# A change to a kernel

A Trainium2 kernel in raw Bass. Each change is traced through the code before it is run; then its result is given, and at the end why.

## The inputs

From the reference program:

~~~python
kernel_name = 'mk_flamingo_gated_d1_seqx_r8_9343a5'
~~~

The reference program's inputs, by name, type and shape:

~~~text
x: float32 [8, 128, 512]
ctx_4096: float32 [8, 128, 512]
mask_BxSxS2_ff1: float32 [8, 128, 128]
g_xattn: float32 [1]
g_ffn: float32 [1]
L0_xattn_wq: float32 [512, 4096]
L0_xattn_wk: float32 [512, 1024]
L0_xattn_wv: float32 [512, 1024]
L0_xattn_wo: float32 [4096, 512]
L0_ffn_W_gate: float32 [1376, 512]
L0_ffn_W_up: float32 [1376, 512]
L0_ffn_W_down: float32 [512, 1376]
~~~

## The kernel

This version passes the check below. Parts that the changes do not touch are left out, as marked.

~~~python
from contextlib import ExitStack
import concourse.bass as bass
from concourse import mybir
P = 128
F32 = mybir.dt.float32
F32R = mybir.dt.float32r
ALU = mybir.AluOpType
ACT = mybir.ActivationFunctionType
AX_X = mybir.AxisListType.X
LN_EPS = 1e-5
MASKED = -1e9
NO_BOUND = 3e38
WARM = 8
RING = 8
# ... lines 15 to 28 left out
):
    B, S, DM = x.shape
    KC = DM // P
    G = wk.shape[0]
    HPG = wo.shape[1]
    FC = w_ffn.shape[0]
    HALF = B // 2
    ROWS = HALF * S
    UNITS = G * B
# ... lines 38 to 44 left out
    def rope_units(g, b):
# ... lines 46 to 48 left out
        units = [(g + 1, half, 0)] if h == 0 else []
        return units + [(g + 1, half, 1 + h)]
    def late_weights(g, b):
# ... lines 52 to 55 left out
        if b >= 5 and g + 2 < G:
            return ([("k", g + 2, 0)] if b == 5 else []) + [("q", g + 2, b - 5)]
        if 1 <= b <= 5 and g == G - 1:
            return [[("gate", 0, 0), ("up", 0, 0), ("gate", 1, 0), ("up", 1, 0), ("down", 0, 0)][b - 1]]
        return []
    def step_weights(t):
# ... lines 62 to 77 stand in the diff
        def sem(name):
            return ctx.enter_context(nc.semaphore(name))
# ... lines 80 to 83 left out
        wq_hi = sb("wq_hi", [P, HPG, KC * P], F32R)
# ... lines 85 to 89 left out
        wo_hi = sb("wo_hi", [P, HPG, DM], F32R)
        wo_lo = sb("wo_lo", [P, HPG, DM], F32R)
        v_hi = sb("v_hi", [P, B, 2 * P], F32R)
        v_lo = sb("v_lo", [P, B, 2 * P], F32R)
        pt_hi = sb("pt_hi", [P, HPG * P], F32R)
        pt_lo = sb("pt_lo", [P, HPG * P], F32R)
        ot_hi = sb("ot_hi", [P, HPG * P], F32R)
        ot_lo = sb("ot_lo", [P, HPG * P], F32R)
        acc = sb("acc", [P, B, DM])
        raw = sb("raw", [P, RING, DM])
        q_rot = sb("q_rot", [P, 2, HPG, ROWS])
        k_rot = sb("k_rot", [P, 2, ROWS])
        bound = sb("bound", [P, B, S])
        tables = sb("tables", [P, 4, P])
        cos_q, sin_q, cos_k, sin_k = (tables[:, n, :] for n in range(4))
        idn = sb("idn", [P, P])
        swap = sb("swap", [P, ROWS])
        rope_c = sb("rope_c", [P, ROWS])
        rope_s = sb("rope_s", [P, ROWS])
        prob = sb("prob", [P, 2, HPG, P])
        rows = sb("rows", [P, 2, DM])
        nmax = sb("nmax", [P, 2, HPG])
        rsum = sb("rsum", [P, 2, HPG])
        rinv = sb("rinv", [P, 2, HPG])
        stats = sb("stats", [P, B, 6])
# ... lines 115 to 120 stand in the diff
        bank = [ctx.enter_context(nc.psum_tensor(f"bank{n}", [P, 512], F32)) for n in range(8)]
        ps_rope = [bank[0], bank[1]]
        ps_v_first = [bank[2], bank[7], bank[5], bank[6]]
        ps_v = bank[2]
# ... lines 125 to 134 stand in the diff
        fw_hi = [flat_hi[:, n * FW:(n + 1) * FW] for n in range(2)]
        fw_lo = [flat_lo[:, n * FW:(n + 1) * FW] for n in range(2)]
        silu = [rope_c, rope_s]
        hid = [prob[:, n, :, :].rearrange("p h k -> p (h k)") for n in range(2)]
        hid_hi = [pt_hi, ot_hi]
        hid_lo = [pt_lo, ot_lo]
        ident_in, tables_in, mask_in, gates_in = sem("ident_in"), sem("tables_in"), sem("mask_in"), sem("gates_in")
        x_in = [sem(f"x_in{b}") for b in range(B)]
        c_in = [sem(f"c_in{b}") for b in range(B)]
        w_in = [sem(f"w_in{n}") for n in range(RING)]
# ... lines 145 to 152 stand in the diff
        rope_done, swap_ok, cos_ok, sin_ok, rot_ok = (
            sem(n) for n in ("rope_done", "swap_ok", "cos_ok", "sin_ok", "rot_ok"))
        v_done, v_hi_ok, v_lo_ok = sem("v_done"), sem("v_hi_ok"), sem("v_lo_ok")
        s_done, s_bound_ok, s_max_ok, exp_ok, rinv_ok, prob_ok = (
            sem(n) for n in ("s_done", "s_bound_ok", "s_max_ok", "exp_ok", "rinv_ok", "prob_ok"))
        pt_done, pt_hi_ok, pt_lo_ok = sem("pt_done"), sem("pt_hi_ok"), sem("pt_lo_ok")
        o_done, ot_hi_ok, ot_lo_ok = sem("o_done"), sem("ot_hi_ok"), sem("ot_lo_ok")
        wo_done, acc_ok = sem("wo_done"), sem("acc_ok")
        gate_done, up_done, dn_done = sem("gate_done"), sem("up_done"), sem("dn_done")
        silu_ok, hid_ok, hid_hi_ok, hid_lo_ok, y_done, y_ok = (
            sem(n) for n in ("silu_ok", "hid_ok", "hid_hi_ok", "hid_lo_ok", "y_done", "y_ok"))
# ... lines 164 to 182 left out
        def weight(blk, hi):
# ... lines 184 to 189 left out
                return (wv_hi if hi else wv_lo)[:, 2 * m:2 * m + 2, :].rearrange("p k r -> p (k r)")
            if kind == "o":
# ... lines 192 to 197 stand in the diff
            def load_c(b):
                sp.dma_start(c_raw(b), ctx_t[b].rearrange("p k r -> p (k r)")).then_inc(c_in[b], 16)
            def load_x(b):
                sp.dma_start(acc[:, b, :], x[b]).then_inc(x_in[b], 16)
            def load_w(blk):
# ... lines 203 to 212 stand in the diff
                    of = wk[i]
                elif kind == "v":
                    of = wv[i, m]
                elif kind == "o":
                    of = wo[i, m]
                else:
                    of = w_ffn[i % FC, ("gate", "up", "down").index(kind)]
                sp.dma_start(raw[:, n % RING, :], of).then_inc(w_in[n % RING], 16)
            def store(b):
                sp.wait_ge(y_ok, b + 1)
                sp.dma_start(out[b], acc[:, b, :]).then_inc(out_stored, 16)
# ... lines 224 to 232 left out
            for b in range(HALF, B):
                load_c(b)
            sp.dma_start(tables[:, :, :], rope.rearrange("n p r -> p n r")).then_inc(tables_in, 16)
            for h in range(HPG):
                load_w(("q", 0, h))
            for b in range(HALF, B):
# ... lines 239 to 250 stand in the diff
            for t in range(STEPS):
                for blk in step_weights(t):
                    load_w(blk)
                if t == FC + 1:
                    for b in range(HALF):
                        store(b)
            for b in range(HALF, B):
                store(b)
            sp.wait_ge(out_stored, 16 * B)
        @block.tensor
        def _(pe):
            def product(out_ps, lhs, rhs, first=True, last=True):
                (lh, ll), (rh, rl) = lhs, rhs
                pe.matmul(out_ps, lh, rh, start=first, stop=False)
# ... lines 265 to 275 stand in the diff
                else:
                    pe.wait_ge(c_lo_ok, C_POOL.index(b) + 1)
            def keep_clock(products):
                for _ in range(products):
                    pe.matmul(bank[3][:, 0:P], idn[:, :], idn[:, :], start=True, stop=True)
            def transpose_x(b, ps):
                for k in range(KC):
# ... lines 283 to 296 stand in the diff
                if pair == 0:
                    context_ready(b)
# ... lines 299 to 301 left out
                    ps = ps_v_first[b % 4]
                else:
                    weights_ready(("v", pair, 1))
                    pe.wait_ge(v_lo_ok, n)
                    ps = ps_v
                for k in range(KC):
                    mm = product(ps[:, 0:2 * P], (part(c_hi, b)[:, k, :], part(c_lo, b)[:, k, :]),
                                 (wv_hi[:, k, :], wv_lo[:, k, :]), k == 0, k == KC - 1)
                mm.then_inc(v_done, 1)
            def project_rope(unit):
                g, half, j = unit
                n = rope_no[unit]
                if n >= 2:
                    pe.wait_ge(cos_ok, n - 1)
                if j == 0:
                    weights_ready(("k", g, 0))
                    w, act = (wk_hi[:, :], wk_lo[:, :]), (c_hi, c_lo)
                else:
                    weights_ready(("q", g, j - 1))
                    w, act = (wq_hi[:, j - 1, :], wq_lo[:, j - 1, :]), (xn_hi, xn_lo)
                for k in range(KC):
                    c = slice(k * P, (k + 1) * P)
                    mm = product(ps_rope[n % 2][:, :], (w[0][:, c], w[1][:, c]),
                                 (act[0][:, half, k, :], act[1][:, half, k, :]), k == 0, k == KC - 1)
                mm.then_inc(rope_done, 1)
            def scores(u):
                g, b = u // B, u % B
                half, r = b // HALF, slice((b % HALF) * P, (b % HALF + 1) * P)
                pe.wait_ge(rot_ok, rope_no[(g, half, HPG)] + 1)
                if u >= 2:
                    pe.wait_ge(exp_ok, u - 1)
                for h in range(HPG):
                    mm = pe.matmul(ps_s[u % 2][:, h * P:(h + 1) * P], q_rot[:, half, h, r], k_rot[:, half, r],
                                   start=True, stop=True)
                mm.then_inc(s_done, 1)
            def spread_probs(u):
                pe.wait_ge(prob_ok, u + 1)
                if u >= 1:
                    pe.wait_ge(pt_lo_ok, u)
                for h in range(HPG):
                    mm = pe.transpose(ps_pt[:, h * P:(h + 1) * P], prob[:, u % 2, h, :], idn[:, :])
                mm.then_inc(pt_done, 1)
            def weigh_values(u):
                g, b = u // B, u % B
                pe.wait_ge(pt_lo_ok, u + 1)
                pe.wait_ge(v_lo_ok, g // 2 * B + b + 1)
                if u >= 1:
                    pe.wait_ge(ot_lo_ok, u)
                product(ps_o[:, :], (v_hi[:, b, v_cols(g)], v_lo[:, b, v_cols(g)]),
                        (pt_hi[:, :], pt_lo[:, :])).then_inc(o_done, 1)
            def project_out(u):
                pe.wait_ge(ot_lo_ok, u + 1)
                if u >= 1:
                    pe.wait_ge(acc_ok, u)
                for h in range(HPG):
                    weights_ready(("o", u // B, h))
                    c = slice(h * P, (h + 1) * P)
                    product(ps_wo[:, :], (ot_hi[:, c], ot_lo[:, c]), (wo_hi[:, h, :], wo_lo[:, h, :]),
                            h == 0, h == HPG - 1).then_inc(wo_done, 1)
            def gate_or_up(t, kind, ps, done):
                weights_ready((kind, t, 0))
                half, at = t // FC, ("gate", "up").index(kind) * DM
                for k in range(KC):
                    c = slice(at + k * P, at + (k + 1) * P)
                    mm = product(ps[:, :], (fw_hi[t % 2][:, c], fw_lo[t % 2][:, c]),
                                 (xn_hi[:, half, k, :], xn_lo[:, half, k, :]), k == 0, k == KC - 1)
                mm.then_inc(done, 1)
            def gate(t):
                if t == 0 or t == FC:
                    pe.wait_ge(xn_lo_ok, B + HALF * (t // FC + 1))
                if t >= 2:
# ... lines 373 to 379 stand in the diff
                first, last = t % FC == 0, t % FC == FC - 1
                pe.wait_ge(hid_lo_ok, t + 1)
                weights_ready(("down", t, 0))
                if t == FC:
                    pe.wait_ge(y_ok, HALF)
# ... lines 385 to 394 stand in the diff
                    if last:
                        mm.then_inc(y_done, 1)
                    elif r == HALF - 1:
                        mm.then_inc(dn_done, 1)
# ... lines 399 to 402 left out
            project_rope((0, 0, 0))
            project_v(0, 4)
            project_v(0, 5)
            first_transpose_x(0)
# ... lines 407 to 415 stand in the diff
            first_transpose_x(4)
            first_transpose_x(5)
            project_rope((0, 0, 3))
            first_transpose_x(6)
            first_transpose_x(7)
            project_rope((0, 0, 4))
            pe.wait_ge(xn_lo_ok, B)
            project_rope((0, 1, 1))
            project_rope((0, 1, 2))
            pe.wait_ge(bound_ok, 1)
# ... lines 426 to 470 stand in the diff
            def split_c(b):
                act.wait_ge(c_in[b], 16)
                act.activation(part(c_hi, b), chunks(c_raw(b)), ACT.Copy).then_inc(c_hi_ok, 1)
            def split_w(blk):
                n = block_no[blk]
                kind, i, m = blk
                act.wait_ge(w_in[n % RING], 16 * (n // RING + 1))
# ... lines 478 to 485 left out
                elif kind in ("gate", "up", "down") and i < 2:
                    act.wait_ge(rope_done, rope_no[(G - 1, 1, 0)] + 1)
# ... lines 488 to 491 left out
                elif kind == "down":
                    if i - 2 == FC - 1:
                        act.wait_ge(y_done, HALF)
                    else:
                        act.wait_ge(dn_done, i - 1 if i - 2 < FC - 1 else i - 2)
                act.activation(weight(blk, True), raw[:, n % RING, :], ACT.Copy).then_inc(w_hi_ok, 1)
# ... lines 498 to 503 stand in the diff
                take_xn(b, B + b, ps_x_last[b])
            def swap_halves(unit):
                n = rope_no[unit]
                ps = ps_rope[n % 2]
                act.wait_ge(rope_done, n + 1)
                if n >= 1:
                    act.wait_ge(sin_ok, n)
                act.activation(swap[0:P // 2, :], ps[P // 2:P, :], ACT.Copy)
                act.activation(swap[P // 2:P, :], ps[0:P // 2, :], ACT.Copy).then_inc(swap_ok, 1)
            def take_v(pair, b):
                n = pair * B + b
                ps = ps_v_first[b % 4] if pair == 0 else ps_v
                act.wait_ge(v_done, n + 1)
                act.activation(v_hi[:, b, :], ps[:, 0:2 * P], ACT.Copy).then_inc(v_hi_ok, 1)
            def exponentials(u):
                act.wait_ge(s_max_ok, u + 1)
                for h in range(HPG):
                    e = act.activation(prob[:, u % 2, h, :], ps_s[u % 2][:, h * P:(h + 1) * P], ACT.Exp,
                                       bias=nmax[:, u % 2, h:h + 1], scale=-1.0, accum_out=rsum[:, u % 2, h:h + 1])
                e.then_inc(exp_ok, 1)
            def take_probs(u):
                act.wait_ge(pt_done, u + 1)
                act.activation(pt_hi[:, :], ps_pt[:, :], ACT.Copy).then_inc(pt_hi_ok, 1)
            def take_outputs(u):
                act.wait_ge(o_done, u + 1)
                act.activation(ot_hi[:, :], ps_o[:, :], ACT.Copy).then_inc(ot_hi_ok, 1)
            split_c(0)
            split_w(("v", 0, 0))
            split_w(("v", 0, 1))
            split_c(1)
            split_c(2)
            split_c(3)
            split_w(("k", 0, 0))
# ... lines 537 to 544 left out
            swap_halves((0, 0, 0))
            split_w(("q", 0, 0))
            take_v(0, 4)
            take_v(0, 5)
            first_xn(0)
            first_xn(1)
# ... lines 551 to 602 stand in the diff
                            exponentials(u + 3)
                        for unit in units:
# ... lines 605 to 625 stand in the diff
        @block.vector
        def _(dve):
            def sub(out_lo, whole, hi):
                return dve.tensor_tensor(out_lo, whole, f32(hi), ALU.subtract)
            def split_c(b):
                dve.wait_ge(c_hi_ok, b + 1)
                sub(part(c_lo, b), chunks(c_raw(b)), part(c_hi, b)).then_inc(c_lo_dve_ok, 1)
            def split_w(blk):
                n = block_no[blk]
                dve.wait_ge(w_hi_ok, n + 1)
                sub(weight(blk, False), raw[:, n % RING, :], weight(blk, True)).then_inc(w_lo_dve_ok, 1)
            def ln_stat(b, total):
                if total < B:
                    dve.wait_ge(x_in[b], 16)
                else:
                    dve.wait_ge(acc_ok, UNITS - B + b + 1)
                dve.bn_stats(stats[:, b, :], acc[:, b, :]).then_inc(ln_stats, 1)
            def ln_moments(b, total):
                dve.wait_ge(ln_stats, total + 1)
                dve.bn_aggr(meanvar[:, b, :], stats[:, b, :]).then_inc(ln_aggr, 1)
            def ln_add_eps(b0, b1, aggregated):
                dve.wait_ge(ln_aggr, aggregated)
                dve.tensor_scalar(vareps[:, b0:b1], meanvar[:, b0:b1, 1], LN_EPS, None, ALU.add).then_inc(ln_var, 1)
            def ln_row(b):
                dve.wait_ge(ln_rstd, b // HALF + 1)
                if b >= 2:
# ... lines 652 to 657 stand in the diff
                ln_add_eps(b, b + 1, B + b + 1)
            def split_xn(b, total, ps):
                dve.wait_ge(xn_hi_ok, total + 1)
                sub(part(xn_lo, b), chunks(ps[:, :]), part(xn_hi, b)).then_inc(xn_lo_ok, 1)
            def first_xn(b):
                split_xn(b, b, ps_x_first[b % 2])
            def last_xn(b):
                split_xn(b, B + b, ps_x_last[b])
            def rope_cos(unit):
                n = rope_no[unit]
                dve.wait_ge(swap_ok, n + 1)
                if n >= 1:
                    dve.wait_ge(rot_ok, n)
                dve.tensor_tensor(heads(rope_c[:, :]), heads(ps_rope[n % 2][:, :]),
                                  over_heads(cos_k if unit[2] == 0 else cos_q), ALU.mult).then_inc(cos_ok, 1)
            def rope_sin(unit):
                dve.tensor_tensor(heads(rope_s[:, :]), heads(swap[:, :]),
                                  over_heads(sin_k if unit[2] == 0 else sin_q), ALU.mult).then_inc(sin_ok, 1)
            def rotate(unit):
                rope_cos(unit)
                rope_sin(unit)
            def split_v(pair, b):
                n = pair * B + b
                ps = ps_v_first[b % 4] if pair == 0 else ps_v
                dve.wait_ge(v_hi_ok, n + 1)
                sub(v_lo[:, b, :], ps[:, 0:2 * P], v_hi[:, b, :]).then_inc(v_lo_ok, 1)
            def row_max(u):
                ps = ps_s[u % 2]
                dve.wait_ge(s_done, u + 1)
                dve.tensor_tensor(heads(ps[:, :]), heads(ps[:, :]), over_heads(bound[:, u % B, :]),
                                  ALU.max).then_inc(s_bound_ok, 1)
                dve.wait_ge(s_bound_ok, u + 1)
                dve.tensor_reduce(nmax[:, u % 2, :], heads(ps[:, :]), AX_X, ALU.min).then_inc(s_max_ok, 1)
            def invert_sums(u):
                dve.wait_ge(exp_ok, u + 1)
                dve.reciprocal(rinv[:, u % 2, :], rsum[:, u % 2, :]).then_inc(rinv_ok, 1)
            def split_probs(u):
                dve.wait_ge(pt_hi_ok, u + 1)
                sub(pt_lo[:, :], ps_pt[:, :], pt_hi[:, :]).then_inc(pt_lo_ok, 1)
            def split_outputs(u):
                dve.wait_ge(ot_hi_ok, u + 1)
                sub(ot_lo[:, :], ps_o[:, :], ot_hi[:, :]).then_inc(ot_lo_ok, 1)
            def add_out(u):
                dve.wait_ge(wo_done, HPG * (u + 1))
                b = u % B
                dve.scalar_tensor_tensor(out=acc[:, b, :], in0=ps_wo[:, :], scalar=gate_tanh[:, 0:1],
                                         in1=acc[:, b, :], op0=ALU.mult, op1=ALU.add).then_inc(acc_ok, 1)
            split_c(0)
            split_w(("v", 0, 0))
            split_w(("v", 0, 1))
            split_c(2)
            split_w(("k", 0, 0))
# ... lines 710 to 724 left out
            rotate((0, 0, 0))
            split_v(0, 4)
            split_v(0, 5)
            first_xn(0)
            first_xn(1)
            ln_row(2)
# ... lines 731 to 759 stand in the diff
            row_max(0)
            row_max(1)
            invert_sums(0)
# ... lines 763 to 796 stand in the diff
                    if units:
# ... lines 798 to 818 stand in the diff
                        dve.wait_ge(y_done, b + 1)
                        dve.scalar_tensor_tensor(out=acc[:, b, :], in0=ps_y[r][:, :], scalar=gate_tanh[:, 1:2],
                                                 in1=acc[:, b, :], op0=ALU.mult, op1=ALU.add).then_inc(y_ok, 1)
        @block.gpsimd
        def _(pool):
            def sub(out_lo, whole, hi):
                return pool.tensor_tensor(out_lo, whole, f32(hi), ALU.subtract)
            def split_c(b):
                pool.wait_ge(c_hi_ok, b + 1)
                sub(part(c_lo, b), chunks(c_raw(b)), part(c_hi, b)).then_inc(c_lo_ok, 1)
            def split_w(blk):
                n = block_no[blk]
                pool.wait_ge(w_hi_ok, n + 1)
                sub(weight(blk, False), raw[:, n % RING, :], weight(blk, True)).then_inc(w_lo_ok, 1)
            def ln_power(b0, b1, count):
                pool.wait_ge(ln_var, count)
                pool.tensor_tensor(rstd[:, b0:b1], vareps[:, b0:b1], minus_half[:, b0:b1],
                                   ALU.pow).then_inc(ln_rstd, 1)
            def ln_last(b):
                ln_power(b, b + 1, 2 + b + 1)
                pool.wait_ge(ln_rstd, 2 + b + 1)
                if b >= 2:
                    pool.wait_ge(xt_done, B + b - 1)
                pool.tensor_scalar(rows[:, b % 2, :], acc[:, b, :], meanvar[:, b, 0:1], rstd[:, b:b + 1],
                                   ALU.subtract, ALU.mult).then_inc(ln_rows_pool, 1)
            def rotate(unit):
                n = rope_no[unit]
                pool.wait_ge(cos_ok, n + 1)
                pool.wait_ge(sin_ok, n + 1)
                pool.tensor_tensor(rotated(unit), rope_c[:, :], rope_s[:, :], ALU.add).then_inc(rot_ok, 1)
            def normalise(u):
                pool.wait_ge(rinv_ok, u + 1)
                p4 = prob[:, u % 2, :, :]
                pool.tensor_tensor(p4, p4, rinv[:, u % 2, :].unsqueeze(2).broadcast_to([P, HPG, P]),
                                   ALU.mult).then_inc(prob_ok, 1)
            pool.memset(minus_half[:, :], -0.5).then_inc(half_ok, 1)
            pool.wait_ge(half_ok, 1)
# ... lines 856 to 858 left out
            ln_power(0, HALF, 1)
            split_c(6)
            split_c(7)
            rotate((0, 0, 0))
            for h in range(HPG):
                split_w(("q", 0, h))
            ln_power(HALF, B, 2)
# ... lines 866 to 901 stand in the diff
def rope_tables(n_rows, dim, np):
# ... lines 903 to 909 left out
def kernel(x, ctx_4096, mask_BxSxS2_ff1, g_xattn, g_ffn, L0_xattn_wq, L0_xattn_wk, L0_xattn_wv, L0_xattn_wo,
# ... lines 911 to 917 left out
    B, S, DM = x.shape
    KC, G = DM // P, wk.shape[1] // P
    HPG = wq.shape[1] // (G * P)
# ... lines 921 to 951 left out
~~~

## The check

Each version is built for the chip and then run in the instruction-level simulator with its race detector on. The run must end, and the outputs must be finite and agree with the reference within bounds. A version can fail by a data race, a semaphore race, a deadlock, NaN or inf, wrong values, a read of memory that it has not written, or a refusal by the build. The simulator fills memory that was never written with NaN and refuses most reads of bytes that still belong to an earlier tile.

## Change 1, to the kernel above

~~~diff
--- before.py
+++ after.py
@@ -62,16 +62,18 @@
         blocks = [("down", t + 1, 0)] if t + 1 < STEPS else []
         return blocks + ([("gate", t + 2, 0), ("up", t + 2, 0)] if t + 2 < STEPS else [])
     blocks = [("v", 0, 0), ("v", 0, 1), ("k", 0, 0)] + [("q", 0, h) for h in range(HPG)]
-    blocks += [("k", 1, 0)] + [("q", 1, h) for h in range(3)]
+    blocks += [("o", 0, h) for h in range(HPG)] + [("k", 1, 0)] + [("q", 1, h) for h in range(3)]
     for g in range(G):
-        blocks += [("o", g, h) for h in range(HPG)]
+        if g >= 1:
+            blocks += [("o", g, h) for h in range(HPG)]
         for b in range(B):
             blocks += late_weights(g, b)
     for t in range(STEPS):
         blocks += step_weights(t)
     block_no = {blk: n for n, blk in enumerate(blocks)}
     assert len(block_no) == len(blocks)
-    DVE_BLOCKS = 3
+    dve_blocks = [("v", 0, 0), ("v", 0, 1), ("k", 0, 0)] + [("o", g, h) for g in (0, G - 1) for h in range(HPG)]
+    pool_blocks = [blk for blk in blocks if blk not in dve_blocks]
     with ExitStack() as ctx:
         def sb(name, shape, dt=F32):
             return ctx.enter_context(nc.sbuf_tensor(name, shape, dt))
@@ -115,6 +117,7 @@
         meanvar = sb("meanvar", [P, B, 2])
         vareps = sb("vareps", [P, B])
         rstd = sb("rstd", [P, B])
+        shift = sb("shift", [P, B])
         minus_half = sb("minus_half", [P, B])
         gate_in = sb("gate_in", [P, 2])
         gate_tanh = sb("gate_tanh", [P, 2])
@@ -125,10 +128,10 @@
         ps_s = [bank[3], bank[7]]
         ps_pt, ps_o, ps_wo = bank[4], bank[5], bank[6]
         ps_x_first = [bank[4], bank[3]]
-        ps_x_last = [bank[0], bank[1], bank[0], bank[1], bank[7], bank[3], bank[4], bank[3]]
+        ps_x_last = [bank[0], bank[1], bank[0], bank[1], bank[3], bank[4], bank[7], bank[2]]
         ps_gate = [bank[0], bank[1]]
         ps_up = [bank[2], bank[7]]
-        ps_y = [bank[5], bank[6], bank[4], bank[3]]
+        ps_y = [bank[5], bank[6], bank[3], bank[4]]
         FW = 3 * DM
         flat_hi = c_hi[:, :, :, :].rearrange("p a k r -> p (a k r)")
         flat_lo = c_lo[:, :, :, :].rearrange("p a k r -> p (a k r)")
@@ -145,8 +148,9 @@
         out_stored = sem("out_stored")
         w_hi_ok, w_lo_ok, w_lo_dve_ok = sem("w_hi_ok"), sem("w_lo_ok"), sem("w_lo_dve_ok")
         c_hi_ok, c_lo_ok, c_lo_dve_ok = sem("c_hi_ok"), sem("c_lo_ok"), sem("c_lo_dve_ok")
-        ln_stats, ln_aggr, ln_var, ln_rstd, ln_rows, ln_rows_pool = (
-            sem(n) for n in ("ln_stats", "ln_aggr", "ln_var", "ln_rstd", "ln_rows", "ln_rows_pool"))
+        ln_stats, ln_aggr, ln_var, ln_rstd, ln_shift, ln_rows, ln_rows_act, ln_rows_pool = (
+            sem(n) for n in ("ln_stats", "ln_aggr", "ln_var", "ln_rstd", "ln_shift", "ln_rows", "ln_rows_act",
+                             "ln_rows_pool"))
         half_ok = sem("half_ok")
         xt_done, xn_hi_ok, xn_lo_ok = sem("xt_done"), sem("xn_hi_ok"), sem("xn_lo_ok")
         bound_cmp, bound_ok, tanh_ok = sem("bound_cmp"), sem("bound_ok"), sem("tanh_ok")
@@ -192,6 +196,10 @@
                 return (wo_hi if hi else wo_lo)[:, m, :]
             at = ("gate", "up", "down").index(kind) * DM
             return (fw_hi if hi else fw_lo)[n % 2][:, at:at + DM]
+        def weight_split(blk):
+            if blk in dve_blocks:
+                return w_lo_dve_ok, dve_blocks.index(blk) + 1
+            return w_lo_ok, pool_blocks.index(blk) + 1
         block = ctx.enter_context(nc.Block())
         @block.sync
         def _(sp):
@@ -203,10 +211,7 @@
                 n = block_no[blk]
                 kind, i, m = blk
                 if n >= RING:
-                    if n - RING < DVE_BLOCKS:
-                        sp.wait_ge(w_lo_dve_ok, n - RING + 1)
-                    else:
-                        sp.wait_ge(w_lo_ok, n - RING - DVE_BLOCKS + 1)
+                    sp.wait_ge(*weight_split(blocks[n - RING]))
                 if kind == "q":
                     of = wq[i, m]
                 elif kind == "k":
@@ -239,12 +244,15 @@
                 load_x(b)
             sp.dma_start(bound[:, :, :], mask).then_inc(mask_in, 16)
             sp.dma_start(gate_in[:, :], gates).then_inc(gates_in, 16)
+            for h in range(HPG):
+                load_w(("o", 0, h))
             load_w(("k", 1, 0))
             for h in range(3):
                 load_w(("q", 1, h))
             for g in range(G):
-                for h in range(HPG):
-                    load_w(("o", g, h))
+                if g >= 1:
+                    for h in range(HPG):
+                        load_w(("o", g, h))
                 for b in range(B):
                     for blk in late_weights(g, b):
                         load_w(blk)
@@ -265,11 +273,7 @@
                 pe.matmul(out_ps, lh, rl, start=False, stop=False)
                 return pe.matmul(out_ps, ll, rh, start=False, stop=last)
             def weights_ready(blk):
-                n = block_no[blk]
-                if n < DVE_BLOCKS:
-                    pe.wait_ge(w_lo_dve_ok, n + 1)
-                else:
-                    pe.wait_ge(w_lo_ok, n - DVE_BLOCKS + 1)
+                pe.wait_ge(*weight_split(blk))
             def context_ready(b):
                 if b in C_DVE:
                     pe.wait_ge(c_lo_dve_ok, C_DVE.index(b) + 1)
@@ -283,14 +287,19 @@
                     mm = pe.transpose(ps[:, k * P:(k + 1) * P], rows[:, b % 2, k * P:(k + 1) * P], idn[:, :])
                 mm.then_inc(xt_done, 1)
             def first_transpose_x(b):
-                pe.wait_ge(ln_rows, b + 1)
+                if b < HALF:
+                    pe.wait_ge(ln_rows, b + 1)
+                else:
+                    pe.wait_ge(ln_rows_act, b - HALF + 1)
                 if b >= 2:
                     pe.wait_ge(xn_lo_ok, b - 1)
                 transpose_x(b, ps_x_first[b % 2])
             def last_transpose_x(b):
                 pe.wait_ge(ln_rows_pool, b + 1)
-                if b >= 2:
+                if b in (2, 3):
                     pe.wait_ge(xn_lo_ok, B + b - 1)
+                elif b in (6, 7):
+                    pe.wait_ge(hid_ok, b - 4)
                 transpose_x(b, ps_x_last[b])
             def project_v(pair, b):
                 n = pair * B + b
@@ -373,7 +382,9 @@
                     pe.wait_ge(silu_ok, t - 1)
                 gate_or_up(t, "gate", ps_gate[t % 2], gate_done)
             def up(t):
-                if t >= 2:
+                if t in (3, 4):
+                    pe.wait_ge(xn_lo_ok, B + t + 4)
+                elif t >= 2:
                     pe.wait_ge(hid_ok, t - 1)
                 gate_or_up(t, "up", ps_up[t % 2], up_done)
             def down(t):
@@ -385,10 +396,8 @@
                 for r in range(HALF):
                     if t == 0 and r == 1:
                         pe.wait_ge(acc_ok, UNITS)
-                    if t == 0 and r == 2:
-                        pe.wait_ge(xn_lo_ok, 2 * B - 1)
-                    if t == 0 and r == 3:
-                        pe.wait_ge(xn_lo_ok, 2 * B)
+                    if t == 0 and r >= 2:
+                        pe.wait_ge(xn_lo_ok, B + r + 3)
                     c = slice(r * P, (r + 1) * P)
                     mm = product(ps_y[r][:, :], (hid_hi[t % 2][:, c], hid_lo[t % 2][:, c]),
                                  (fw_hi[t % 2][:, 2 * DM:], fw_lo[t % 2][:, 2 * DM:]), first, last)
@@ -407,9 +416,9 @@
             first_transpose_x(1)
             project_v(0, 6)
             project_v(0, 7)
+            project_rope((0, 1, 0))
             first_transpose_x(2)
             first_transpose_x(3)
-            project_rope((0, 1, 0))
             pe.wait_ge(xn_lo_ok, HALF)
             project_rope((0, 0, 1))
             project_rope((0, 0, 2))
@@ -426,45 +435,48 @@
             scores(0)
             scores(1)
             project_rope((0, 1, 3))
+            scores(2)
             project_rope((0, 1, 4))
             spread_probs(0)
-            scores(2)
+            scores(3)
             for g in range(G):
                 for b in range(B):
                     u = g * B + b
                     units = rope_units(g, b)
                     if u == 0:
-                        scores(3)
                         project_rope(units[0])
                         weigh_values(0)
                         spread_probs(1)
                         project_rope(units[1])
                         continue
-                    project_out(u - 1)
                     weigh_values(u)
                     if u + 1 < UNITS:
                         spread_probs(u + 1)
+                    project_out(u - 1)
                     if u + 3 < UNITS:
                         scores(u + 3)
                     if g % 2 == 1 and g // 2 + 1 < PAIRS:
                         project_v(g // 2 + 1, b)
                     for unit in units:
                         project_rope(unit)
-                    if g == G - 1 and b >= 3:
-                        last_transpose_x(b - 3)
-            gate(0)
+                    if g == G - 1 and 2 <= b <= 5:
+                        last_transpose_x(b - 2)
+                    if g == G - 1 and b == 6:
+                        gate(0)
+                    if g == G - 1 and b == 7:
+                        up(0)
             project_out(UNITS - 1)
+            gate(1)
+            last_transpose_x(4)
+            up(1)
             last_transpose_x(5)
-            up(0)
-            gate(1)
-            last_transpose_x(6)
-            up(1)
-            last_transpose_x(7)
             down(0)
             for t in range(1, STEPS):
                 if t + 1 < STEPS:
                     gate(t + 1)
                     up(t + 1)
+                if t <= 2:
+                    last_transpose_x(t + 5)
                 down(t)
         @block.scalar
         def _(act):
@@ -498,6 +510,11 @@
             def take_xn(b, total, ps):
                 act.wait_ge(xt_done, total + 1)
                 act.activation(part(xn_hi, b), chunks(ps[:, :]), ACT.Copy).then_inc(xn_hi_ok, 1)
+            def ln_row(b):
+                act.wait_ge(ln_shift, 1)
+                act.wait_ge(xt_done, b - 1)
+                act.activation(rows[:, b % 2, :], acc[:, b, :], ACT.Identity,
+                               bias=shift[:, b:b + 1], scale=rstd[:, b:b + 1]).then_inc(ln_rows_act, 1)
             def first_xn(b):
                 take_xn(b, b, ps_x_first[b % 2])
             def last_xn(b):
@@ -551,52 +568,60 @@
             split_w(("q", 0, 1))
             take_v(0, 6)
             take_v(0, 7)
+            swap_halves((0, 1, 0))
             first_xn(2)
             first_xn(3)
             split_w(("q", 0, 2))
             split_w(("q", 0, 3))
-            swap_halves((0, 1, 0))
+            ln_row(4)
+            ln_row(5)
             swap_halves((0, 0, 1))
             act.wait_ge(gates_in, 16)
             act.activation(gate_tanh[:, :], gate_in[:, :], ACT.Tanh).then_inc(tanh_ok, 1)
             swap_halves((0, 0, 2))
+            ln_row(6)
+            ln_row(7)
             first_xn(4)
             first_xn(5)
-            act.wait_ge(bound_cmp, 1)
-            act.activation(bound[:, :, :], bound[:, :, :], ACT.Copy, scale=-NO_BOUND, bias=-MASKED).then_inc(bound_ok, 1)
             swap_halves((0, 0, 3))
             first_xn(6)
             first_xn(7)
+            act.wait_ge(bound_cmp, 1)
+            act.activation(bound[:, :, :], bound[:, :, :], ACT.Copy, scale=-NO_BOUND, bias=-MASKED).then_inc(bound_ok, 1)
             swap_halves((0, 0, 4))
+            split_w(("o", 0, 0))
+            split_w(("o", 0, 1))
+            swap_halves((0, 1, 1))
+            split_w(("o", 0, 2))
+            split_w(("o", 0, 3))
+            swap_halves((0, 1, 2))
             split_w(("k", 1, 0))
-            swap_halves((0, 1, 1))
-            split_w(("q", 1, 0))
-            swap_halves((0, 1, 2))
-            split_w(("q", 1, 1))
             exponentials(0)
             exponentials(1)
             swap_halves((0, 1, 3))
-            split_w(("q", 1, 2))
+            split_w(("q", 1, 0))
+            exponentials(2)
+            take_probs(0)
             swap_halves((0, 1, 4))
-            take_probs(0)
-            exponentials(2)
+            exponentials(3)
             for g in range(G):
                 for b in range(B):
                     u = g * B + b
                     units = rope_units(g, b)
-                    if b == 0:
-                        for h in range(HPG):
-                            split_w(("o", g, h))
                     if u == 0:
                         swap_halves(units[0])
                         take_outputs(0)
                         take_probs(1)
-                        exponentials(3)
+                        split_w(("q", 1, 1))
+                        split_w(("q", 1, 2))
                         swap_halves(units[1])
                     else:
                         take_outputs(u)
                         if u + 1 < UNITS:
                             take_probs(u + 1)
+                        if b == 0:
+                            for h in range(HPG):
+                                split_w(("o", g, h))
                         if g % 2 == 1 and g // 2 + 1 < PAIRS:
                             take_v(g // 2 + 1, b)
                         if u + 3 < UNITS:
@@ -605,21 +630,20 @@
                             swap_halves(unit)
                     for blk in late_weights(g, b):
                         split_w(blk)
-                    if g == G - 1 and b >= 3:
-                        last_xn(b - 3)
+                    if g == G - 1 and 2 <= b <= 5:
+                        last_xn(b - 2)
             for t in range(STEPS):
                 act.wait_ge(gate_done, t + 1)
                 act.activation(silu[t % 2][:, :], ps_gate[t % 2][:, :], ACT.Silu).then_inc(silu_ok, 1)
-                if t == 0:
-                    last_xn(5)
-                if t == 1:
-                    last_xn(7)
                 if t + 1 < STEPS:
                     split_w(("down", t + 1, 0))
                 act.wait_ge(hid_ok, t + 1)
                 act.activation(hid_hi[t % 2][:, :], hid[t % 2], ACT.Copy).then_inc(hid_hi_ok, 1)
                 if t == 0:
-                    last_xn(6)
+                    last_xn(4)
+                    last_xn(5)
+                if t in (1, 2):
+                    last_xn(t + 5)
                 if t + 2 < STEPS:
                     split_w(("gate", t + 2, 0))
                     split_w(("up", t + 2, 0))
@@ -652,6 +676,10 @@
                     dve.wait_ge(xt_done, b - 1)
                 dve.tensor_scalar(rows[:, b % 2, :], acc[:, b, :], meanvar[:, b, 0:1], rstd[:, b:b + 1],
                                   ALU.subtract, ALU.mult).then_inc(ln_rows, 1)
+            def ln_shifts():
+                dve.wait_ge(ln_rstd, 2)
+                dve.scalar_tensor_tensor(out=shift[:, HALF:B], in0=meanvar[:, HALF:B, 0], scalar=-1.0,
+                                         in1=rstd[:, HALF:B], op0=ALU.mult, op1=ALU.mult).then_inc(ln_shift, 1)
             def ln_last(b):
                 ln_stat(b, B + b)
                 ln_moments(b, B + b)
@@ -731,29 +759,30 @@
             ln_row(3)
             split_v(0, 6)
             split_v(0, 7)
-            first_xn(2)
-            first_xn(3)
             for b in range(HALF, B):
                 ln_stat(b, b)
             for b in range(HALF, B):
                 ln_moments(b, b)
             ln_add_eps(HALF, B, B)
+            first_xn(2)
+            first_xn(3)
             rotate((0, 1, 0))
-            ln_row(4)
-            ln_row(5)
+            ln_shifts()
             rotate((0, 0, 1))
-            dve.wait_ge(mask_in, 16)
-            dve.tensor_scalar(bound[:, :, :], bound[:, :, :], 0.0, None, ALU.not_equal).then_inc(bound_cmp, 1)
             rotate((0, 0, 2))
             first_xn(4)
             first_xn(5)
-            ln_row(6)
-            ln_row(7)
+            dve.wait_ge(mask_in, 16)
+            dve.tensor_scalar(bound[:, :, :], bound[:, :, :], 0.0, None, ALU.not_equal).then_inc(bound_cmp, 1)
             rotate((0, 0, 3))
             first_xn(6)
             first_xn(7)
             rotate((0, 0, 4))
+            split_w(("o", 0, 0))
+            split_w(("o", 0, 1))
             rotate((0, 1, 1))
+            split_w(("o", 0, 2))
+            split_w(("o", 0, 3))
             dve.wait_ge(bound_ok, 1)
             dve.wait_ge(tanh_ok, 1)
             rotate((0, 1, 2))
@@ -763,34 +792,36 @@
             rope_cos((0, 1, 3))
             invert_sums(1)
             rope_sin((0, 1, 3))
+            row_max(2)
+            split_probs(0)
             rotate((0, 1, 4))
-            split_probs(0)
-            row_max(2)
             invert_sums(2)
+            row_max(3)
             for g in range(G):
                 for b in range(B):
                     u = g * B + b
                     units = rope_units(g, b)
                     if u == 0:
                         rotate(units[0])
+                        invert_sums(3)
                         split_outputs(0)
                         split_probs(1)
-                        row_max(3)
-                        rope_cos(units[1])
-                        invert_sums(3)
-                        rope_sin(units[1])
+                        rotate(units[1])
                         continue
-                    add_out(u - 1)
                     split_outputs(u)
                     if u + 1 < UNITS:
                         split_probs(u + 1)
+                    if g == G - 1 and b == 0:
+                        for h in range(HPG):
+                            split_w(("o", g, h))
+                    add_out(u - 1)
                     if g % 2 == 1 and g // 2 + 1 < PAIRS:
                         split_v(g // 2 + 1, b)
                     if u + 3 < UNITS:
                         row_max(u + 3)
                     if units:
                         rope_cos(units[0])
-                    if g == G - 1 and b >= 1:
+                    if g == G - 1 and 1 <= b <= HALF:
                         ln_last(b - 1)
                     if u + 3 < UNITS:
                         invert_sums(u + 3)
@@ -798,21 +829,22 @@
                         rope_sin(units[0])
                     for unit in units[1:]:
                         rotate(unit)
-                    if g == G - 1 and b >= 3:
-                        last_xn(b - 3)
+                    if g == G - 1 and 2 <= b <= 5:
+                        last_xn(b - 2)
             add_out(UNITS - 1)
-            ln_last(B - 1)
-            last_xn(5)
+            for b in range(HALF, B):
+                ln_last(b)
             for t in range(STEPS):
-                if t == 1:
-                    last_xn(7)
                 dve.wait_ge(silu_ok, t + 1)
                 dve.wait_ge(up_done, t + 1)
                 dve.tensor_tensor(hid[t % 2], ps_up[t % 2][:, :], silu[t % 2][:, :], ALU.mult).then_inc(hid_ok, 1)
                 dve.wait_ge(hid_hi_ok, t + 1)
                 sub(hid_lo[t % 2][:, :], hid[t % 2], hid_hi[t % 2][:, :]).then_inc(hid_lo_ok, 1)
                 if t == 0:
-                    last_xn(6)
+                    last_xn(4)
+                    last_xn(5)
+                if t in (1, 2):
+                    last_xn(t + 5)
                 if t % FC == FC - 1:
                     for r in range(HALF):
                         b = t // FC * HALF + r
@@ -866,36 +898,38 @@
             rotate((0, 1, 0))
             for h in range(HPG):
                 rotate((0, 0, 1 + h))
+            rotate((0, 1, 1))
+            rotate((0, 1, 2))
             split_w(("k", 1, 0))
-            rotate((0, 1, 1))
-            split_w(("q", 1, 0))
-            rotate((0, 1, 2))
-            split_w(("q", 1, 1))
             normalise(0)
             normalise(1)
             rotate((0, 1, 3))
-            split_w(("q", 1, 2))
+            split_w(("q", 1, 0))
+            normalise(2)
             rotate((0, 1, 4))
-            normalise(2)
+            normalise(3)
             for g in range(G):
                 for b in range(B):
                     u = g * B + b
-                    if b == 0:
-                        for h in range(HPG):
-                            split_w(("o", g, h))
                     units = rope_units(g, b)
                     if u == 0:
                         rotate(units[0])
+                        split_w(("q", 1, 1))
+                        split_w(("q", 1, 2))
                         units = units[1:]
-                    if u + 3 < UNITS:
+                    elif b == 0 and g + 1 < G:
+                        for h in range(HPG):
+                            split_w(("o", g, h))
+                    if 4 <= u + 3 < UNITS:
                         normalise(u + 3)
                     for unit in units:
                         rotate(unit)
                     for blk in late_weights(g, b):
                         split_w(blk)
-                    if g == G - 1 and b >= 1:
+                    if g == G - 1 and 1 <= b <= HALF:
                         ln_last(b - 1)
-            ln_last(B - 1)
+            for b in range(HALF, B):
+                ln_last(b)
             for t in range(STEPS):
                 for blk in step_weights(t):
                     split_w(blk)
~~~

### Trace

1. Hunks in order.
- Block list: ("o",0,h) moves ahead of ("k",1,0); `dve_blocks` and `pool_blocks` replace `DVE_BLOCKS`.
- New `shift` [P, B].
- `ps_x_last` and `ps_y` remap banks 2, 3, 4 and 7.
- New semaphores `ln_shift`, `ln_rows_act`; `weight_split` feeds the SP and PE waits on `w_lo_ok` and `w_lo_dve_ok`.
- SP loads o(0) earlier.
- PE: `first_transpose_x`, `last_transpose_x`, `up` and `down` get other waits; scores(2) moves earlier and scores(3) is now written before the group loop; `project_out(u - 1)` moves behind `weigh_values(u)` and `spread_probs(u + 1)`.
- ACT: an `ln_row` for rows 4..7; exponentials(2) and (3) move earlier; o splits for g >= 1 follow `take_probs`.
- DVE: `ln_shifts`; row_max(2) and (3) earlier; o splits for g = 0 and G-1; add_out later; ln_last reordered.
- Pool: normalise(3) and the q1 splits move; o is split only for middle groups.

2. Do the weight counts still agree? Blocks begin v, v, k, q0..q3 (0..6), o0..o3 (7..10), k1 (11), q1 0..2 (12..14). ACT splits in that order: q's, `split_w(("o", 0, 0))` to ("o",0,3), ("k",1,0), ("q",1,0), then ("q",1,1) and ("q",1,2) at u = 0. `w_hi_ok >= n + 1` therefore names the right block. DVE splits v, v, k, four o(0), then four o(G-1), the order of `dve_blocks`. Pool splits four q, k1, q1 0..2, the late blocks and middle o's, then the blocks of `step_weights`, the order of `pool_blocks`. For n = 8, SP waits `weight_split(blocks[0])` = `w_lo_dve_ok >= 1`. These counts close.

3. Is the ACT layer-norm row fed and ordered? Output is (acc - mean)*rstd, and the new form is acc*rstd + shift with shift = -mean*rstd. `ln_shifts` waits `ln_rstd >= 2`, which Pool raises after both `ln_power` calls, and writes shift[:, 4:8]; ACT waits `ln_shift >= 1`. The Trainium skill (ScalarE: Activation LUTs) says scale and bias may be [128,1] pointer operands, so the operands are legal. Row 4 overwrites rows[0] after `xt_done >= 3`, hence after transpose 2; row 7 overwrites rows[1] after `xt_done >= 6`, hence after transpose 5. Could it deadlock? Pool reaches `ln_power(HALF, B, 2)` after the q splits, whose hi halves ACT issues before `ln_row(4)`. It closes.

4. Next, the attention prologue. `prob = sb("prob", [P, 2, HPG, P])` is unchanged, so units 0 and 2 share slot 0, and units 1 and 3 share slot 1. `exponentials(u)` waits only `s_max_ok >= u + 1` and writes prob[:, u % 2]. Slot readers are Pool `normalise(u - 2)` and PE `spread_probs(u - 2)`, which signals `pt_done`.

Before the change PE ran `spread_probs(0)` then `scores(2)`, and ACT ran `take_probs(0)` (waiting `pt_done >= 1`) before `exponentials(2)`. Either one ordered the overwrite.

After it, PE runs `scores(2)`, `project_rope((0, 1, 4))`, `spread_probs(0)`, `scores(3)`. ACT runs `exponentials(2)` and then `take_probs(0)`. Does another path carry transpose 0 to exponentials(2)? Its `s_max_ok >= 3` comes from DVE row_max(2), which now stands ahead of `split_probs(0)` and waits `s_done >= 3` from scores(2), before transpose 0 on PE. The scores(2) wait `exp_ok >= 1` names exponentials(0), which precedes normalise(0). The only Pool signal DVE needs shortly before is in `rope_cos((0, 1, 3))`, whose rotation wait is satisfied by an earlier rotation; Pool issues `rotate((0, 1, 2))` before `normalise(0)` and `rotate((0, 1, 3))` after it. No edge is found from spread_probs(0) to exponentials(2): PE reading prob[:, 0] is unordered with ACT writing it.

5. Does unit 3 do better? ACT issues `exponentials(3)` before the group loop, while `take_probs(1)` stands inside it at u = 0. PE issues `scores(3)` first, then `project_rope(units[0])`, `weigh_values(0)`, `spread_probs(1)`. Row_max(3) on DVE is likewise before the loop, ahead of `split_probs(1)`. So `s_max_ok >= 4` can be met with transpose 1 not even issued, and exponentials(3) writes prob[:, 1], which `spread_probs(1)` must still read. The reverse order is not enforced either: `spread_probs(1)` waits `prob_ok >= 2` and `pt_lo_ok >= 1`, raised by normalise(1) and split_probs(0), neither behind exponentials(3). This is a second unordered write and read of one slot, which can make unit 1 use unit 3's exponentials.

6. A steady trip: u = 1. ACT has `take_outputs(1)`, `take_probs(2)`, then exponentials(4). Exponentials(4) reuses slot 0 last read by spread_probs(2), and `take_probs(2)` waits `pt_done >= 3` first. The loop order for prob closes; only the prologue is broken.

7. ot in the same trip. PE now issues `weigh_values(1)`, `spread_probs(2)`, `project_out(0)`. `take_outputs(1)` waits `o_done >= 2` and writes `ot_hi[:, :]`, a single buffer. `project_out(0)` reads ot_hi and ot_lo of unit 0. Formerly `project_out(u - 1)` preceded `weigh_values(u)`; the Trainium skill (TensorE: Matmul & The Clock Gate) says matmuls complete in program order, so `o_done` covered it. Now `o_done >= 2` fires before project_out(0) has run, and no `wo_done` wait stands in `take_outputs`. DVE `split_outputs(1)` also comes ahead of `add_out(0)`, so ot_lo is overwritten without that order too. This is a third race, repeated on each later unit.

8. The remaining places, briefly. The o(g) hi split has its reuse wait among left-out lines, so it is not judged. At the tail, `last_transpose_x(4)` uses bank 3 and (5) bank 4, and `down(0)` guards r = 2 and 3 with `xn_lo_ok >= 13` and `>= 14`, which match rows 4 and 5. `last_transpose_x(6)` on bank 7 waits `hid_ok >= 2` and (7) on bank 2 waits `hid_ok >= 3`; `up(3)` and `up(4)` wait `xn_lo_ok >= 15` and `>= 16`. Those close.

9. Weighing. No blocked cycle was found before these accesses: scores(2) and scores(3) wait only on exponentials(0) and (1), which ACT issues earlier. The first fault met is the prologue overwrite of `prob`, by exponentials(2) against normalise(0) or spread_probs(0), then exponentials(3) against spread_probs(1); the ot overwrite follows at u = 1. The missing orders hold on any timing, so the race detector should report them before wrong outputs can be compared. The forecast is a data race.

Verdict before the run: it fails with a data race (chance of passing: 3 in 100).

### Result

The version failed with a data race.

~~~text
RaceCondition: Single-core race (core 0)
WRITE(prob) without proper synchronization with prior op READ(prob) which is PE instruction #269, but this WRITE is only synchronized with PE instructions through #256.
Prior Instruction I-704 :  PE Matmult wait:S[prob_ok]>=1 out=[dt.float32@bank4_set:[[512, 128], [1, 128]]] in=[dt.float32@idn_set:[[128, 128], [1, 128]], dt.float32@prob_set:[[1024, 128], [1, 128]]] start_tensor_calc=True stop_tensor_calc=True is_transpose=True tile_size=(128, 128) tile_position=(0, 0) 
Current Instruction I-5412 : ACT Activation wait:S[s_max_ok]>=3 out=[dt.float32@prob_set:[[1024, 128], [1, 128]], dt.float32@rsum_set:[[8, 128], [1, 1]]] in=[dt.float32@bank3_set:[[512, 128], [1, 128]], dt.float32@nmax_set:[[8, 128], [1, 1]], -1, 0] func=ActivationFunctionType.Exp 
  Fil
~~~

## Trying a fix

Step 4 found this: I-5412, waiting s_max_ok>=3, is exponentials(2), and I-704, waiting prob_ok>=1, belongs to spread_probs(0). A repair must put pt_done before each slot reuse, also for step 5; for the ot overwrite of step 7 it can wait for wo_done. The message is cut.

~~~diff
--- before.py
+++ after.py
@@ -535,4 +535,6 @@
             def exponentials(u):
                 act.wait_ge(s_max_ok, u + 1)
+                if u >= 2:
+                    act.wait_ge(pt_done, u - 1)
                 for h in range(HPG):
                     e = act.activation(prob[:, u % 2, h, :], ps_s[u % 2][:, h * P:(h + 1) * P], ACT.Exp,
@@ -544,4 +546,6 @@
             def take_outputs(u):
                 act.wait_ge(o_done, u + 1)
+                if u >= 1:
+                    act.wait_ge(wo_done, HPG * u)
                 act.activation(ot_hi[:, :], ps_o[:, :], ACT.Copy).then_inc(ot_hi_ok, 1)
             split_c(0)
~~~

The waits order transposes 0 and 1 before exponentials(2) and (3), and project_out(u - 1) before ot_hi and, through ot_hi_ok, ot_lo are rewritten. The risk is a cycle, but PE reaches spread_probs(1) without a later ACT signal, and project_out(u - 1) needs only signals from earlier trips. Left-out reuse waits for the earlier o splits could still hide a fault. A pass is likely. Chance of passing: 80 in 100.

The patched version passed the check.

The run confirms that the patched version passes; it was not run on a chip. The patch cures the fault: `pt_done` orders transpose u - 2 before exponentials(u), and `wo_done` orders project_out(u - 1) before the ot overwrite. It gives up the overlap of exponentials(2) and (3) with transposes 0 and 1, and of the ot overwrite with project_out(u - 1). The try says that a repair must put `pt_done` before each slot reuse, which is too strict. From exponentials(4) on, `take_probs(u - 2)` already waits for the same count on ACT, as step 6 found, so the added wait changes nothing there. For units 2 and 3, putting the old order back would also restore the path. No run tested the slot 1 part or the `wo_done` wait alone. The forecast's doubt about the earlier o splits rests on left-out lines.

## Why change 1 failed

The deciding rule, from the message and code: the overwrite needs a semaphore path from the last read. In the passing kernel `take_probs(0)` waited `pt_done >= 1` on ACT before exponentials(2), and scores(2) followed the transposes on PE.

A chip would be exposed too: the Trainium skill (Trainium Architecture — The Big Picture) says engines synchronize only through semaphores, so unit 0's probabilities could be overwritten before PE reads them; this was not tried on a chip.

The trace in hindsight. The forecast was right, and step 4 decided it. One detail is false. Step 9 says that scores(2) and scores(3) wait only on exponentials(0) and (1); `scores` also waits for `rot_ok`, but for the count that scores(0) already met, so the conclusion stands.

The first result settles the slot 0 doubt only. The slot 1 pair of step 5 and the ot pair of step 7 were not reported; the patched version orders both, but no run shows either as a fault by itself. Step 8 left the o(g) split unjudged because its wait is left out.

To carry over. When a write is moved earlier, or the last read of its slot later, and the two are on different engines, trace the write's waits back to that read. If no path is left, restore the order, or add a wait or a slot.
